# A change to a kernel

A Trainium2 kernel in Tile for eight cores. Each change is traced through the code before it is run; then its result is given, and at the end why.

## The inputs

From the reference program:

~~~python
kernel_name = 'mk_xattn_ffn_d1_seqx_r2_b9cb98'
~~~

The reference program's inputs, by name, type and shape, before any split over the cores:

~~~text
x: bfloat16 [16, 512, 512]
ctx_1024: bfloat16 [16, 120, 512]
L0_xattn_Wq: bfloat16 [512, 512]
L0_xattn_Wk: bfloat16 [512, 512]
L0_xattn_Wv: bfloat16 [512, 512]
L0_xattn_Wo: bfloat16 [512, 512]
L0_ffn_w_gate: bfloat16 [1536, 512]
L0_ffn_w_up: bfloat16 [1536, 512]
L0_ffn_w_down: bfloat16 [512, 1536]
~~~

## The kernel

This version passes the check below.

~~~python
import numpy as np
from concourse import mybir, bass
from concourse.libnrt import PhysicalAddress, logical_to_physical_core_id, get_dma_mask_from_physical
A = mybir.AluOpType
AF = mybir.ActivationFunctionType
AX = mybir.AxisListType
ET = mybir.EngineType
BF = mybir.dt.bfloat16
F32 = mybir.dt.float32
I16 = mybir.dt.int16
U16 = mybir.dt.uint16
G8 = [list(range(8))]
MESH = ("core_a", "core_b", "hbm")
QMAX = 32767.0
MAGIC = 12582912.0
SHIFT = 2.0 ** -66
def input_shard_spec():
    return {
        "x": (MESH, None, None),
        "ctx_1024": (MESH, None, None),
        "L0_ffn_w_gate": (MESH, None),
        "L0_ffn_w_up": (MESH, None),
        "L0_ffn_w_down": (MESH, None),
    }
def _consts():
    ident = np.eye(128, dtype=np.float32)
    J = np.zeros((128, 128), np.float32)
    for i in range(64):
        J[2 * i, 2 * i + 1] = -1.0
        J[2 * i + 1, 2 * i] = 1.0
    ones = np.full((128, 32), SHIFT, np.float32)
    inv = 10000.0 ** (-np.arange(0, 32, 2, dtype=np.float64) / 32)
    ang = np.arange(512)[None, :] * inv[(np.arange(128) % 32) // 2][:, None]
    parts = [ident, J.T, J, ones, np.cos(ang), np.sin(ang)]
    return np.concatenate(parts, 1).astype(mybir.dt.np(BF))
def kernel(tc, ins, outs):
    nc = tc.nc
    V, S, P, T = nc.vector, nc.scalar, nc.gpsimd, nc.tensor
    out = outs[0][:, :, :].flatten_outer_dims()
    with tc.sbuf_pool(name="mem", bufs=1) as mem, tc.sbuf_pool(name="small", bufs=1) as sm:
        _body(tc, nc, V, S, P, T, ins, out, mem, sm)
def _body(tc, nc, V, S, P, T, ins, out, mem, sm):
    uid = [0]
    def st(cols, dt=F32):
        uid[0] += 1
        return sm.tile([128, cols], dt, name="sc%d" % uid[0])
    def at(kb, shape, dt, name, bufs=1):
        return mem.tile(shape, dt, name=name, offset=int(kb * 1024), bufs=bufs)
    CW = 128 * 3 + 32 + 1024
    cst = at(0, [128, CW], BF, "cst")
    ident, JT, J, ones = cst[:, 0:128], cst[:, 128:256], cst[:, 256:384], cst[:, 384:416]
    cosT, sinT = cst[:, 416:928], cst[:, 928:1440]
    eps = sm.tile([128, 1], F32, name="eps")
    V.memset(eps[:], 1e-5)
    x1 = at(4, [128, 8, 512], BF, "x1")
    WgT = at(12, [128, 4, 1536], BF, "WgT")
    WuT = at(24, [128, 4, 1536], BF, "WuT")
    WdT = at(36, [128, 8, 12, 64], BF, "WdT")
    hT = at(48, [128, 4, 1024], BF, "hT")
    hmax = at(154, [128, 2, 512], BF, "hmax")
    def exchange(vals, nv, ppool, ptag, between=None, after=None):
        uid[0] += 1
        e = sm.tile([128, 8, nv], F32, name="ex%d" % uid[0])
        with tc.collective(replica_groups=G8, shared_outs=[e[:]], sems=1) as cc:
            (r,) = cc.sems
            inc = cc.remote_dma_broadcast_einops(e[:], vals[:], remote_sem=r, repeat="R p f -> S p R f")
            cc.wait_inc(r, inc, acquire=[e[:]])
        if between:
            between()
        m = st(nv, BF)
        V.tensor_reduce(out=m[:], in_=e[:].rearrange("p r f -> p f r"), axis=AX.X, op=A.max)
        pt = ppool.tile([128, 2, 512], F32, name="pex", tag=ptag)
        for j in range(nv):
            T.matmul(pt[:, 0, 128 * j:128 * j + 128], lhsT=m[:, j:j + 1].broadcast_to([128, 128]), rhs=ident, start=True, stop=True)
        if after:
            after()
        res = st(nv)
        V.tensor_reduce(out=res[:], in_=pt[:, 0, 0:128 * nv].rearrange("p (f n) -> p f n", f=nv), axis=AX.X, op=A.max)
        return res
    def ts(out_, in_, s1, op0, s2=None, op1=None):
        if op1 is None:
            V.tensor_scalar(out=out_, in0=in_, scalar1=s1, scalar2=None, op0=op0)
        else:
            V.tensor_scalar(out=out_, in0=in_, scalar1=s1, scalar2=s2, op0=op0, op1=op1)
    with tc.psum_pool(name="psa", bufs=2) as psa, tc.psum_pool(name="pso", bufs=4) as pso, \
            tc.manual_schedule(engines={ET.SP, ET.Pool}):
        S.preload_act_table_set("natural_log_exp_and_others")
        tab = nc.inline_tensor(_consts(), name="cst_table")
        xt = at(56, [128, 8, 512], BF, "xt")
        xl = ins["x"][:, :, :].flatten_outer_dims().rearrange("(t p) d -> p t d", p=128)
        cx = at(96, [128, 2, 512], BF, "cx")
        Wt = {n: at(kb, [128, 4, 512], BF, n) for n, kb in (("Wq", 80), ("Wk", 84), ("Wv", 88), ("Wo", 92))}
        wg = at(168, [128, 2, 512], BF, "wg")
        wu = at(170, [128, 2, 512], BF, "wu")
        wd = at(172, [128, 768], BF, "wd")
        def load_x(i):
            nc.sync.dma_start(out=xt[:, 2 * i:2 * i + 2, :], in_=xl[:, 2 * i:2 * i + 2, :])
        def load_w(n):
            nc.sync.dma_start(out=Wt[n][:], in_=ins["L0_xattn_" + n][:, :].rearrange("(k p) e -> p k e", p=128))
        load_x(0)
        nc.sync.dma_start(out=cst[:, 0:128], in_=tab[:, 0:128])
        load_x(1)
        nc.sync.dma_start(out=cx[0:120], in_=ins["ctx_1024"][:, :, :].rearrange("b s d -> s b d"))
        load_w("Wk")
        load_w("Wq")
        nc.sync.dma_start(out=cst[:, 128:CW], in_=tab[:, 128:CW])
        load_x(2)
        load_x(3)
        load_w("Wv")
        nc.sync.dma_start(out=wg[0:96], in_=ins["L0_ffn_w_gate"][:, :].rearrange("(a p) d -> p a d", p=96))
        nc.sync.dma_start(out=wu[0:96], in_=ins["L0_ffn_w_up"][:, :].rearrange("(a p) d -> p a d", p=96))
        for i in range(2):
            nc.sync.dma_start(out=wd[64 * i:64 * i + 64, :], in_=ins["L0_ffn_w_down"][:, 768 * i:768 * i + 768])
        load_w("Wo")
        def psA():
            return psa.tile([128, 2, 512], F32, name="pA", tag="a")
        def psW(shape, dt=F32):
            return pso.tile(shape, dt, name="pW", tag="w")
        warm1 = sm.tile([128, 1], BF, name="warm1")
        V.memset(warm1[:], 1.0)
        warm_in = at(148, [128, 512], BF, "warm_in")
        V.memset(warm_in[:], 0.0)
        def warm(p_, n):
            for _ in range(n):
                T.matmul(p_, lhsT=warm_in[:, 0:128], rhs=warm_in[:, 0:p_.shape[1]], start=True, stop=True)
        def stats(srcs, mv=None):
            uid[0] += 1
            bs = sm.tile([128, 2, 6], F32, name="bs%d" % uid[0])
            if mv is None:
                mv = sm.tile([128, 2, 2], F32, name="mv%d" % uid[0])
            for j in range(2):
                V.bn_stats(out=bs[:, j, :], in_=srcs[j])
            for j in range(2):
                V.bn_aggr(out=mv[:, j, :], in_=bs[:, j, :])
            nm, ln, rs = st(2), st(2), st(2)
            ts(nm[:], mv[:, :, 0], -1.0, A.mult)
            S.activation(out=ln[:], in_=mv[:, :, 1], func=AF.Ln, bias=eps[:, 0:1])
            S.activation(out=rs[:], in_=ln[:], func=AF.Exp, scale=-0.5)
            return nm, rs
        def apply_pool(src, dst, i, co):
            for j in range(2):
                P.tensor_scalar(out=dst[:, 2 * i + j, :], in0=src[:, 2 * i + j, :], scalar1=co[0][:, j:j + 1], scalar2=co[1][:, j:j + 1], op0=A.add, op1=A.mult)
        def apply(src, dst, i, co):
            for j in range(2):
                ts(dst[:, 2 * i + j, :], src[:, 2 * i + j, :], co[0][:, j:j + 1], A.add, co[1][:, j:j + 1], A.mult)
        def transpose_pair(src, i, dst, eng):
            pt = psW([128, 2, 4, 128], BF)
            for j in range(2):
                for k in range(4):
                    T.transpose(pt[:, j, k, :], src[:, 2 * i + j, 128 * k:128 * k + 128], ident)
            o_ = dst.rearrange("p k (j c) -> p j k c", j=2)
            if eng is S:
                S.activation(out=o_, in_=pt[:], func=AF.Copy)
            else:
                V.tensor_copy(out=o_, in_=pt[:])
        def xtile(i):
            return [xt[:, 2 * i + j, :] for j in range(2)]
        xn = at(64, [128, 8, 512], BF, "xn")
        xnT = [at(72 + 4 * b, [128, 4, 512], BF, "xnT%d" % b) for b in range(2)]
        cT = at(98, [128, 4, 2, 120], BF, "cT")
        kraw = at(54, [128, 4, 2, 120], BF, "kraw")
        k1 = at(100, [128, 4, 2, 120], BF, "k1")
        k2 = at(102, [128, 4, 2, 120], BF, "k2")
        krj = at(104, [128, 2, 4, 2, 120], BF, "krj")
        Vt = at(108, [128, 2, 512], BF, "Vt")
        t1 = [at(110 + 4 * b, [128, 4, 512], BF, "t1_%d" % b) for b in range(2)]
        t2 = [at(118 + 4 * b, [128, 4, 512], BF, "t2_%d" % b) for b in range(2)]
        def k_pair(mp):
            pk = psW([128, 2, 2, 120])
            for j in range(2):
                for k in range(4):
                    T.matmul(pk[:, j, :, :], lhsT=Wt["Wk"][:, k, 128 * (2 * mp + j):128 * (2 * mp + j) + 128], rhs=cT[:, k, :, :], start=k == 0, stop=k == 3)
            S.activation(out=kraw[:, 2 * mp:2 * mp + 2, :, :], in_=pk[:], func=AF.Copy)
        def k_rope(mp):
            for tb, dst in ((cosT, k1), (sinT, k2)):
                V.tensor_tensor(out=dst[:, 2 * mp:2 * mp + 2, :, :].rearrange("p m b c -> p (m b) c"), in0=kraw[:, 2 * mp:2 * mp + 2, :, :].rearrange("p m b c -> p (m b) c"), in1=tb[:, None, 0:120].broadcast_to([128, 4, 120]), op=A.mult)
        def k_merge(m):
            pk = psW([128, 2, 2, 120])
            T.matmul(pk[:, 0, :, :], lhsT=ident, rhs=k1[:, m, :, :], start=True, stop=False)
            T.matmul(pk[:, 0, :, :], lhsT=JT, rhs=k2[:, m, :, :], start=False, stop=True)
            T.matmul(pk[:, 1, :, :], lhsT=J, rhs=k1[:, m, :, :], start=True, stop=False)
            T.matmul(pk[:, 1, :, :], lhsT=ident, rhs=k2[:, m, :, :], start=False, stop=True)
            S.activation(out=krj[:, :, m, :, :], in_=pk[:], func=AF.Copy)
        def q_proj(b, m, eng):
            qb = at(126 + 4 * b + m, [128, 512], BF, "qb_%d%d" % (b, m))
            pq = psW([128, 512])
            for k in range(4):
                T.matmul(pq[:], lhsT=Wt["Wq"][:, k, 128 * m:128 * m + 128], rhs=xnT[b][:, k, :], start=k == 0, stop=k == 3)
            if eng is S:
                S.activation(out=qb[:], in_=pq[:], func=AF.Copy)
            else:
                V.tensor_copy(out=qb[:], in_=pq[:])
            V.tensor_tensor(out=t1[b][:, m, :], in0=qb[:], in1=cosT, op=A.mult)
            V.tensor_tensor(out=t2[b][:, m, :], in0=qb[:], in1=sinT, op=A.mult)
        wv_, qs_ = {}, {}
        def quant_scale(w, np_, nblk, n):
            wv = w[0:np_].rearrange("p a d -> p (a d)") if len(w.shape) == 3 else w[0:np_]
            wv_[n] = wv.rearrange("p (n c) -> p n c", c=32)
            am = sm.tile([128, nblk], F32, name=n + "am")
            V.tensor_reduce(out=am[0:np_], in_=wv_[n], axis=AX.X, op=A.max, apply_absolute_value=True)
            ts(am[0:np_], am[0:np_], 1.0 / 7.0, A.mult, 1e-12, A.max)
            ri = sm.tile([128, nblk], F32, name=n + "ri")
            V.reciprocal(out=ri[0:np_], in_=am[0:np_])
            qs_[n] = am, ri
        def quant_rows(np_, nblk, n):
            am, ri = qs_[n]
            q = at({"g": 48, "u": 50, "d": 52}[n], [128, nblk, 32], I16, "wq" + n)
            P.tensor_tensor(out=q[0:np_], in0=wv_[n], in1=ri[0:np_, :, None].broadcast_to([np_, nblk, 32]), op=A.mult)
            r = at({"g": 174, "u": 176, "d": 178}[n], [128, nblk, 32], BF, "wr" + n)
            P.tensor_tensor(out=r[0:np_], in0=q[0:np_], in1=am[0:np_, :, None].broadcast_to([np_, nblk, 32]), op=A.mult)
            return r
        def gather(dst, src, pat):
            with tc.collective(replica_groups=G8, shared_outs=[dst], sems=1) as cc:
                (r,) = cc.sems
                inc = cc.remote_dma_broadcast_einops(dst, src, remote_sem=r, repeat=pat)
                cc.wait_inc(r, inc, acquire=[dst])
        def gather_gu(r, dst, n):
            r = r[:].rearrange("p n c -> p (n c)").rearrange("p (a d) -> p a d", a=2)
            pt = psW([128, 4, 256], BF)
            for a in range(2):
                for k in range(4):
                    T.transpose(pt[:, k, 96 * a:96 * a + 96], r[0:96, a, 128 * k:128 * k + 128], ident[0:96, 0:96])
            wT = at({"g": 181.5, "u": 183}[n], [128, 4, 192], BF, "wT" + n)
            V.tensor_copy(out=wT[:], in_=pt[:, :, 0:192])
            gather(dst[:], wT[:], "R p k c -> S p k (R c)")
        def gather_d(r):
            r = r[:].rearrange("p n c -> p (n c)")
            pt = psW([128, 6, 2, 64], BF)
            for i in range(6):
                T.transpose(pt[:, i, :, :], r[:, 128 * i:128 * i + 128], ident)
            wT = at(180, [128, 12, 64], BF, "wTd")
            V.tensor_copy(out=wT[:].rearrange("p (h i) c -> p i h c", h=2), in_=pt[:])
            gather(WdT[:], wT[:], "R p i c -> S p R i c")
        attnT = [at(72 + 4 * b, [128, 4, 512], BF, "attnT%d" % b) for b in range(2)]
        scs, es = {}, {}
        def scores(b, g):
            sc = [psA() for _ in range(2)]
            for kk, tt, first in ((0, t1, True), (1, t2, False)):
                for r in range(4):
                    T.matmul(sc[r // 2][0:120, r % 2, :], lhsT=krj[32 * r:32 * r + 32, kk, g, b, :], rhs=tt[b][32 * r:32 * r + 32, g, :], start=first, stop=not first, tile_position=(32 * r, 0))
            scs[b, g] = sc
        def expo(b, g):
            es[b, g] = []
            for j in range(2):
                e = at(156, [128, 2, 512], BF, "e", 6)
                S.activation(out=e[0:120], in_=scs[b, g][j][0:120], func=AF.Exp, scale=32.0 ** -0.5)
                es[b, g].append(e)
        def pv_(b, g):
            Dp, Op = psW([128, 512]), psW([128, 512])
            for r in range(4):
                T.matmul(Dp[32 * r:32 * r + 32, :], lhsT=ones[0:120, :], rhs=es[b, g][r // 2][0:120, r % 2, :], start=True, stop=True, tile_position=(0, 32 * r))
            for r in range(4):
                h = 4 * g + r
                T.matmul(Op[32 * r:32 * r + 32, :], lhsT=Vt[0:120, b, 32 * h:32 * h + 32], rhs=es[b, g][r // 2][0:120, r % 2, :], start=True, stop=True, tile_position=(0, 32 * r))
            l = at(134, [128, 512], F32, "rD", 3)
            S.activation(out=l[:], in_=Dp[:], func=AF.Ln)
            rb = at(142, [128, 512], BF, "rDb", 3)
            S.activation(out=rb[:], in_=l[:], func=AF.Exp, scale=-1.0)
            V.tensor_tensor(out=attnT[b][:, g, :], in0=Op[:], in1=rb[:], op=A.mult)
        def safe_attention():
            tg = [at(162 + 2 * i, [128, 2, 512], BF, "sa_t%d" % i) for i in range(2)]
            kg, vg = at(166, [128, 2, 2, 120], BF, "sa_k"), at(167, [128, 2, 128], BF, "sa_v")
            with tc.For_i(0, 4) as g:
                one = bass.ds(g, 1)
                for b in range(2):
                    for i, tt in enumerate((t1, t2)):
                        P.tensor_copy(out=tg[i][:, b:b + 1, :], in_=tt[b][:, one, :])
                    P.tensor_copy(out=kg[:, b, :, :], in_=krj[:, b, one, :, :].rearrange("p o b c -> p (o b) c"))
                P.tensor_copy(out=vg[0:120], in_=Vt[0:120, :, bass.ds(128 * g, 128)])
                for b in range(2):
                    sc = [psA() for _ in range(2)]
                    for r in range(4):
                        for kk in range(2):
                            T.matmul(sc[r // 2][0:120, r % 2, :], lhsT=kg[32 * r:32 * r + 32, kk, b, :], rhs=tg[kk][32 * r:32 * r + 32, b, :], start=kk == 0, stop=kk == 1, tile_position=(32 * r, 0))
                    z, zm = at(64, [128, 4, 512], F32, "sa_z"), at(126, [128, 4, 512], F32, "sa_m")
                    for j in range(2):
                        S.activation(out=z[0:120, 2 * j:2 * j + 2, :], in_=sc[j][0:120], func=AF.Copy)
                    P.partition_all_reduce(zm[0:120], z[0:120], 120, bass.bass_isa.ReduceOp.max)
                    V.tensor_tensor(out=z[0:120], in0=z[0:120], in1=zm[0:120], op=A.subtract)
                    e_ = at(156, [128, 4, 512], BF, "sa_e")
                    S.activation(out=e_[0:120], in_=z[0:120], func=AF.Exp, scale=32.0 ** -0.5)
                    Dp, Op = psW([128, 512]), psW([128, 512])
                    for r in range(4):
                        T.matmul(Dp[32 * r:32 * r + 32, :], lhsT=ones[0:120, :], rhs=e_[0:120, r, :], start=True, stop=True, tile_position=(0, 32 * r))
                        T.matmul(Op[32 * r:32 * r + 32, :], lhsT=vg[0:120, b, 32 * r:32 * r + 32], rhs=e_[0:120, r, :], start=True, stop=True, tile_position=(0, 32 * r))
                    rd_ = at(160, [128, 512], F32, "sa_d")
                    V.reciprocal(out=rd_[:], in_=Dp[:])
                    V.tensor_tensor(out=attnT[b][:, one, :].rearrange("p o c -> p (o c)"), in0=Op[:], in1=rd_[:], op=A.mult)
        h_ = at(64, [128, 8, 512], BF, "h_")
        mv2 = sm.tile([128, 8, 2], F32, name="mv2")
        def project(i):
            for t in (2 * i, 2 * i + 1):
                po = psW([128, 512])
                for k in range(4):
                    T.matmul(po[:], lhsT=attnT[t // 4][:, k, 128 * (t % 4):128 * (t % 4) + 128], rhs=Wt["Wo"][:, k, :], start=k == 0, stop=k == 3)
                V.tensor_tensor(out=x1[:, t, :], in0=po[:], in1=xt[:, t, :], op=A.add)
            return stats([x1[:, t, :] for t in (2 * i, 2 * i + 1)], mv2[:, 2 * i:2 * i + 2, :])
        def project_part(po, i, ks):
            for j in range(2):
                t = 2 * i + j
                for k in ks:
                    if k == 0:
                        T.matmul(po[:, j, :], lhsT=ident, rhs=xt[:, t, :], start=True, stop=False)
                    T.matmul(po[:, j, :], lhsT=attnT[t // 4][:, k, 128 * (t % 4):128 * (t % 4) + 128], rhs=Wt["Wo"][:, k, :], start=False, stop=k == 3)
        def residual(po, i):
            S.activation(out=x1[:, 2 * i:2 * i + 2, :], in_=po[:], func=AF.Copy)
            return stats([po[:, j, :] for j in range(2)], mv2[:, 2 * i:2 * i + 2, :])
        def absmax(i, h_=h_):
            if i == 0:
                ts(hmax[:].bitcast(U16), h_[:, 0:2, :].bitcast(U16), 0x7fff, A.bitwise_and)
                return
            ab = at(150, [128, 2, 512], BF, "ab", 2)
            ts(ab[:].bitcast(U16), h_[:, 2 * i:2 * i + 2, :].bitcast(U16), 0x7fff, A.bitwise_and)
            V.tensor_tensor(out=hmax[:], in0=hmax[:], in1=ab[:], op=A.max)
        pw = psW([128, 512])
        warm(pw[:], 8)
        co = {0: stats(xtile(0))}
        pt = psW([128, 4, 256], BF)
        for b in range(2):
            for k in range(4):
                T.transpose(pt[:, k, 128 * b:128 * b + 120], cx[0:120, b, 128 * k:128 * k + 128], ident[0:120, 0:120])
        S.activation(out=cT[:], in_=pt[:].rearrange("p k (b c) -> p k b c", b=2)[:, :, :, 0:120], func=AF.Copy)
        apply(xt, xn, 0, co[0])
        co[1] = stats(xtile(1))
        pw = psW([128, 512])
        warm(pw[:], 2)
        transpose_pair(xn, 0, xnT[0][:, :, 0:256], V)
        k_pair(0)
        k_pair(1)
        apply(xt, xn, 1, co[1])
        k_rope(0)
        k_rope(1)
        transpose_pair(xn, 1, xnT[0][:, :, 256:512], V)
        q_proj(0, 0, S)
        k_merge(0)
        scores(0, 0)
        k_merge(1)
        q_proj(0, 1, S)
        expo(0, 0)
        k_merge(2)
        k_merge(3)
        co[2] = stats(xtile(2))
        scores(0, 1)
        expo(0, 1)
        q_proj(0, 2, S)
        for b in range(2):
            pv = psW([128, 512])
            for k in range(4):
                T.matmul(pv[0:120, :], lhsT=cT[:, k, b, :], rhs=Wt["Wv"][:, k, :], start=k == 0, stop=k == 3)
            S.activation(out=Vt[0:120, b, :], in_=pv[0:120, :], func=AF.Copy)
        apply(xt, xn, 2, co[2])
        pv_(0, 0)
        scores(0, 2)
        expo(0, 2)
        q_proj(0, 3, S)
        co[3] = stats(xtile(3))
        apply(xt, xn, 3, co[3])
        transpose_pair(xn, 2, xnT[1][:, :, 0:256], V)
        transpose_pair(xn, 3, xnT[1][:, :, 256:512], V)
        pv_(0, 1)
        scores(0, 3)
        expo(0, 3)
        q_proj(1, 0, V)
        quant_scale(wg, 96, 32, "g")
        rg = quant_rows(96, 32, "g")
        pv_(0, 2)
        scores(1, 0)
        expo(1, 0)
        q_proj(1, 1, V)
        quant_scale(wu, 96, 32, "u")
        P.tensor_scalar(out=Wt["Wo"][:], in0=Wt["Wo"][:], scalar1=SHIFT, scalar2=1.0, op0=A.mult, op1=A.mult)
        ru = quant_rows(96, 32, "u")
        quant_scale(wd, 128, 24, "d")
        rd = quant_rows(128, 24, "d")
        pv_(0, 3)
        gather_gu(rg, WgT, "g")
        scores(1, 1)
        expo(1, 1)
        q_proj(1, 2, V)
        co[0] = project(0)
        pv_(1, 0)
        scores(1, 2)
        expo(1, 2)
        q_proj(1, 3, V)
        gather_gu(ru, WuT, "u")
        apply(x1, h_, 0, co[0])
        co[1] = project(1)
        pv_(1, 1)
        scores(1, 3)
        expo(1, 3)
        absmax(0)
        transpose_pair(h_, 0, hT[:, :, 0:256], V)
        pv_(1, 2)
        apply(x1, h_, 1, co[1])
        gather_d(rd)
        absmax(1)
        po2, po3 = psA(), psA()
        pv_(1, 3)
        transpose_pair(h_, 1, hT[:, :, 256:512], V)
        project_part(po2, 2, [0, 1, 2])
        project_part(po3, 3, [0, 1, 2])
        project_part(po2, 2, [3])
        co[2] = residual(po2, 2)
        project_part(po3, 3, [3])
        co[3] = residual(po3, 3)
        apply(x1, h_, 2, co[2])
        transpose_pair(h_, 2, hT[:, :, 512:768], S)
        absmax(2)
        apply(x1, h_, 3, co[3])
        transpose_pair(h_, 3, hT[:, :, 768:1024], S)
        absmax(3)
        hm = st(1)
        def hmax_reduce():
            V.tensor_tensor(out=hmax[:, 0, :], in0=hmax[:, 0, :], in1=hmax[:, 1, :], op=A.max)
            V.tensor_reduce(out=hm[:], in_=hmax[:, 0, :], axis=AX.X, op=A.max)
        ok, okm, cnt = sm.tile([128, 8], F32, name="ok"), st(1, BF), sm.tile([1, 1], mybir.dt.int32, name="cnt")
        V.tensor_tensor(out=ok[:], in0=mv2[:, :, 1], in1=mv2[:, :, 1], op=A.is_equal)
        V.tensor_reduce(out=okm[:], in_=ok[:], axis=AX.X, op=A.min)
        pc = psW([1, 1])
        T.matmul(pc[:], lhsT=okm[:], rhs=warm1[:], start=True, stop=True)
        V.tensor_copy(out=cnt[:], in_=pc[:])
        hmax_reduce()
        good = nc.values_load(cnt[0:1, 0:1], min_val=0, max_val=128)
        with tc.If(good < 128):
            safe_attention()
            hh = at(64, [128, 8, 512], BF, "hh")
            for i in range(4):
                c_ = project(i)
                apply(x1, hh, i, c_)
                transpose_pair(hh, i, hT[:, :, 256 * i:256 * i + 256], S)
                absmax(i, hh)
            hmax_reduce()
    with tc.psum_pool(name="psf", bufs=4) as psf:
        S.activation(out=st(1)[:], in_=hm[:], func=AF.Silu)
        def busy(rhs, n):
            w_ = psf.tile([128, 2, 512], F32, name="warm", tag="f")
            for _ in range(n):
                T.matmul(w_[:, 0, 0:rhs.shape[1]], lhsT=ident, rhs=rhs, start=True, stop=True)
        busy(x1[:, 7, :], 4)
        M = exchange(hm, 1, psf, "f", after=lambda: busy(x1[:, 7, :], 10))
        sh, ish = st(1), st(1)
        ts(sh[:], M[:], 1.0 / QMAX, A.mult, 1e-12, A.max)
        V.reciprocal(out=ish[:], in_=sh[:])
        hq = [at(104 + 4 * i, [128, 4, 512], BF, "hq%d" % i) for i in range(2)]
        for i in range(2):
            for k in range(0, 4, 2):
                src = hT[:, k:k + 2, 512 * i:512 * i + 512]
                if i == 0:
                    ts(src.bitcast(I16), src, ish[:, 0:1], A.mult)
                else:
                    S.activation(out=src.bitcast(I16), in_=src, func=AF.Copy, scale=ish[:, 0:1])
                V.tensor_copy(out=hq[i][:, k:k + 2, :], in_=src.bitcast(I16))
        def proj(WT, it):
            p_ = psf.tile([128, 2, 512], F32, name="pf_", tag="f")
            for half in range(2):
                for k in range(4):
                    T.matmul(p_[:, half, :], lhsT=WT[:, k, 128 * it:128 * it + 128], rhs=hq[half][:, k, :], start=k == 0, stop=k == 3)
            return p_
        def fold(acc, src, op, first):
            if first:
                V.tensor_copy(out=acc[:], in_=src)
            else:
                V.tensor_tensor(out=acc[:], in0=acc[:], in1=src, op=op)
        def evac_pair(it, p_):
            return p_[:].rearrange("p a c -> p (a c)")
        Gt = at(56, [128, 12, 1024], BF, "Gt")
        Gi = Gt[:].bitcast(I16)
        Ut = at(80, [128, 12, 1024], BF, "Ut")
        Ui = Ut[:].bitcast(I16)
        gmx, gmn, smn = [at(112 + 2 * i, [128, 1024], BF, n) for i, n in enumerate(("gmx", "gmn", "smn"))]
        gv = sm.tile([128, 3, 2], F32, name="gv")
        def maxred(dst, src, op):
            n = 512
            while n > 128:
                V.tensor_tensor(out=src[:, 0:n], in0=src[:, 0:n], in1=src[:, n:2 * n], op=op)
                n //= 2
            V.tensor_reduce(out=dst, in_=src[:, 0:2 * n], axis=AX.X, op=op, negate=op == A.min)
        for it in range(12):
            pv_ = evac_pair(it, proj(WgT, it))
            S.activation(out=Gt[:, it, :], in_=pv_, func=AF.Copy)
            si = at(122, [128, 1024], BF, "sit", 3)
            S.activation(out=si[:], in_=pv_, func=AF.Silu, scale=sh[:, 0:1])
            if it < 11:
                fold(gmx, Gt[:, it, :], A.max, it == 0)
                fold(gmn, Gt[:, it, :], A.min, it == 0)
                fold(smn, si[:], A.min, it == 0)
            if it == 10:
                for j, (s_, o_) in enumerate(((gmx, A.max), (gmn, A.min), (smn, A.min))):
                    maxred(gv[:, j, 0:1], s_, o_)
            if it == 11:
                for j, (g_, o_) in enumerate(((Gt[:, it, :], A.max), (Gt[:, it, :], A.min), (si[:], A.min))):
                    s_ = (gmx, gmn, smn)[j]
                    V.tensor_tensor(out=s_[:, 0:512], in0=g_[:, 0:512], in1=g_[:, 512:1024], op=o_)
                    V.tensor_tensor(out=s_[:, 0:256], in0=s_[:, 0:256], in1=s_[:, 256:512], op=o_)
                    V.tensor_reduce(out=gv[:, j, 1:2], in_=s_[:, 0:256], axis=AX.X, op=o_, negate=o_ == A.min)
        with tc.manual_schedule(engines={ET.PE, ET.Activation, ET.DVE, ET.Pool}):
            S.activation(out=st(1)[:], in_=si[:, 0:1], func=AF.Sigmoid)
            gv2 = st(3)
            V.tensor_reduce(out=gv2[:], in_=gv[:], axis=AX.X, op=A.max)
            umx = at(118, [128, 1024], BF, "umx")
            ulast = sm.tile([128, 3], BF, name="ulast")
            def up_half(p_, it, half):
                for k in range(4):
                    T.matmul(p_[:, half, :], lhsT=WuT[:, k, 128 * it:128 * it + 128], rhs=hq[half][:, k, :], start=k == 0, stop=k == 3)
            def up(it):
                p_ = psf.tile([128, 2, 512], F32, name="pf_", tag="f")
                up_half(p_, it, 0)
                up_half(p_, it, 1)
                return p_
            def evac_up(it, p_):
                S.activation(out=Ut[:, it, :], in_=evac_pair(it, p_), func=AF.Copy)
            abu = {}
            def uabs(it):
                abu[it] = at(128, [128, 1024], BF, "abt", 3)
                ts(abu[it][:].bitcast(U16), Ut[:, it, :].bitcast(U16), 0x7fff, A.bitwise_and)
            def umax(it):
                fold(umx, abu[it][:], A.max, it == 0)
            def gate_q(it, eng):
                if eng is V:
                    ts(Gi[:, it, :], Gt[:, it, :], c1[:, 0:1], A.mult)
                else:
                    P.tensor_scalar(out=Gi[:, it, :], in0=Gt[:, it, :], scalar1=c1[:, 0:1], scalar2=1.0, op0=A.mult, op1=A.mult)
            sgs, sqs = {}, {}
            def gate_sig(it):
                sgs[it] = at(134, [128, 1024], BF, "sg_t", 3)
                S.activation(out=sgs[it][:], in_=Gi[:, it, :], func=AF.Sigmoid, scale=sg[:, 0:1])
            def gate_sq(it, eng):
                sqs[it] = at(152, [128, 1024], U16, "sqt", 6)
                if eng is V:
                    ts(sqs[it][:], sgs[it][:], 65536.0, A.mult)
                else:
                    P.tensor_scalar(out=sqs[it][:], in0=sgs[it][:], scalar1=65536.0, scalar2=1.0, op0=A.mult, op1=A.mult)
            prs = {}
            def gate_p(it):
                prs[it] = at(140, [128, 1024], BF, "prt", 6)
                V.tensor_tensor(out=prs[it][:], in0=Gi[:, it, :], in1=sqs[it][:], op=A.mult)
            def gate_2(it, eng=V):
                if eng is P:
                    P.tensor_scalar(out=Gi[:, it, :], in0=prs[it][:], scalar1=c2[:, 0:1], scalar2=1.0, op0=A.mult, op1=A.mult)
                    return
                ts(Gi[:, it, :], prs[it][:], c2[:, 0:1], A.mult)
            ps = {}
            ps[0] = up(0)
            evac_up(0, ps[0])
            ps[1] = up(1)
            evac_up(1, ps[1])
            p2 = psf.tile([128, 2, 512], F32, name="pf_", tag="f")
            up_half(p2, 2, 0)
            up_half(p2, 2, 1)
            ps[2] = p2
            GM = exchange(gv2, 3, psf, "f", between=lambda: (uabs(0), umax(0)))
            mg, sg, isg, c1 = st(1), st(1), st(1), st(1)
            V.scalar_tensor_tensor(out=mg[:], in0=GM[:, 0:1], scalar=GM[:, 1:2], in1=sh[:], op0=A.max, op1=A.mult)
            ts(sg[:], mg[:], 1.0 / QMAX, A.mult, 1e-12, A.max)
            V.reciprocal(out=isg[:], in_=sg[:])
            V.tensor_tensor(out=c1[:], in0=isg[:], in1=sh[:], op=A.mult)
            gate_q(0, V)
            mb, mi, ms, mu, mp = st(1, BF), st(1, I16), st(1, BF), st(1, U16), st(1, BF)
            V.tensor_copy(out=mb[:], in_=GM[:, 0:1])
            ts(mi[:], mb[:], c1[:, 0:1], A.mult)
            S.activation(out=ms[:], in_=mi[:], func=AF.Sigmoid, scale=sg[:, 0:1])
            gate_sig(0)
            gate_q(1, V)
            gate_q(2, P)
            gate_q(3, P)
            m2, t65, s2, is2, c2 = st(1), st(1), st(1), st(1), st(1)
            ts(t65[:], sg[:], 1.0 / 65536.0, A.mult)
            uabs(1)
            ts(mu[:], ms[:], 65536.0, A.mult)
            V.tensor_tensor(out=mp[:], in0=mi[:], in1=mu[:], op=A.mult)
            V.scalar_tensor_tensor(out=m2[:], in0=mp[:], scalar=t65[:, 0:1], in1=GM[:, 2:3], op0=A.mult, op1=A.max)
            ts(s2[:], m2[:], 1.0 / QMAX, A.mult, 1e-12, A.max)
            V.reciprocal(out=is2[:], in_=s2[:])
            V.tensor_tensor(out=c2[:], in0=is2[:], in1=t65[:], op=A.mult)
            umax(1)
            for i in range(2, 12):
                if i > 2:
                    ps[i] = up(i)
                evac_up(i, ps[i])
                gate_sig(i - 1)
                gate_sq(i - 2, V if i < 4 else P)
                if i + 2 < 12:
                    gate_q(i + 2, P)
                if 2 < i < 10:
                    gate_p(i - 3)
                if i < 11:
                    uabs(i)
                if 2 < i < 10:
                    gate_2(i - 3)
                if i < 11:
                    umax(i)
            V.tensor_tensor(out=umx[:, 0:512], in0=umx[:, 0:512], in1=umx[:, 512:1024], op=A.max)
            V.tensor_tensor(out=umx[:, 0:256], in0=umx[:, 0:256], in1=umx[:, 256:512], op=A.max)
            V.tensor_reduce(out=ulast[:, 2:3], in_=umx[:, 0:256], axis=AX.X, op=A.max)
            for half in range(2):
                V.tensor_reduce(out=ulast[:, half:half + 1], in_=ps[11][:, half, :], axis=AX.X, op=A.max, apply_absolute_value=True)
            um = st(1)
            V.tensor_reduce(out=um[:], in_=ulast[:], axis=AX.X, op=A.max)
            gate_sig(11)
            gate_sq(10, P)
            def rest():
                gate_p(7)
                gate_sq(11, V)
                gate_2(7)
                gate_p(8)
                gate_2(8)
            UM = exchange(um, 1, psf, "f", between=rest)
            su, isu, cu = st(1), st(1), st(1)
            V.tensor_tensor(out=su[:], in0=UM[:], in1=sh[:], op=A.mult)
            ts(su[:], su[:], 1.0 / QMAX, A.mult, 1e-12, A.max)
            V.reciprocal(out=isu[:], in_=su[:])
            V.tensor_tensor(out=cu[:], in0=isu[:], in1=sh[:], op=A.mult)
            omx = at(120, [128, 1024], BF, "omx")
            olast = sm.tile([128, 2], F32, name="olast")
            abo = {}
            def up_q(it, eng):
                if eng is V:
                    ts(Ui[:, it, :], Ut[:, it, :], cu[:, 0:1], A.mult)
                elif eng is S:
                    S.activation(out=Ui[:, it, :], in_=Ut[:, it, :], func=AF.Copy, scale=cu[:, 0:1])
                else:
                    P.tensor_scalar(out=Ui[:, it, :], in0=Ut[:, it, :], scalar1=cu[:, 0:1], scalar2=1.0, op0=A.mult, op1=A.mult)
            def prod(it, eng):
                eng.tensor_tensor(out=Ut[:, it, :], in0=Gi[:, it, :], in1=Ui[:, it, :], op=A.mult)
            def oabs(it, eng):
                abo[it] = at(122, [128, 1024], BF, "abo", 6)
                if eng is S:
                    S.activation(out=abo[it][:], in_=Ut[:, it, :], func=AF.Abs)
                else:
                    ts(abo[it][:].bitcast(U16), Ut[:, it, :].bitcast(U16), 0x7fff, A.bitwise_and)
            def ofold(it, first=False):
                fold(omx, abo[it][:], A.max, first)
            up_q(0, V)
            up_q(1, S)
            up_q(2, P)
            up_q(3, P)
            prod(0, V)
            gate_p(9)
            oabs(0, S)
            prod(1, V)
            gate_2(9, P)
            up_q(4, S)
            oabs(1, S)
            ofold(0, True)
            prod(2, V)
            up_q(5, P)
            gate_p(10)
            gate_2(10, P)
            oabs(2, S)
            ofold(1)
            prod(3, V)
            gate_p(11)
            up_q(6, P)
            gate_2(11, P)
            up_q(7, S)
            for it in range(4, 12):
                if it in (5, 6, 7, 8):
                    up_q(it + 3, P if it < 8 else S)
                oabs(it - 1, S if it < 11 else V)
                ofold(it - 2)
                prod(it, V)
            oabs(11, V)
            ofold(10)
            ofold(11)
            busy(abo[9][:, 0:512], 12)
            om = st(1)
            maxred(om[:], omx, A.max)
            OM = exchange(om, 1, psf, "f", after=lambda: busy(abo[11][:, 0:512], 12))
            s2u, so, iso, co = st(1), st(1), st(1), st(1)
            V.tensor_tensor(out=s2u[:], in0=s2[:], in1=su[:], op=A.mult)
            V.tensor_tensor(out=so[:], in0=OM[:], in1=s2u[:], op=A.mult)
            ts(so[:], so[:], 1.0 / QMAX, A.mult, 1e-12, A.max)
            V.reciprocal(out=iso[:], in_=so[:])
            V.tensor_tensor(out=co[:], in0=iso[:], in1=s2u[:], op=A.mult)
        NS = 11
        yt = [at(112 + t, [128, 512], BF, "y%d" % t) for t in range(8)]
        every = [at(kb, [128, 8, 512], BF, "ev%d" % t) for t, kb in enumerate((12, 20, 28, 48, 104, 160, 168, 176))]
        orow = out.rearrange("(r t p) d -> p r t d", r=8, p=128)
        parts = [(t, 0, 512) for t in range(5)] + [(t, lo, lo + 256) for t in range(5, 8) for lo in (0, 256)]
        for t, lo, hi in parts:
            tk = slice(128 * t, 128 * t + 128)
            if lo == 0:
                ts(Gi[:, :, tk], Ut[:, :, tk], co[:, 0:1], A.mult)
                V.tensor_copy(out=Ut[:, :, tk], in_=Gi[:, :, tk])
            pd = psf.tile([128, 2, 512], F32, name="pd", tag="f")
            for it in range(12):
                T.matmul(pd[:, 0, 0:hi - lo].rearrange("p (r c) -> p r c", c=64), lhsT=Ut[:, it, tk], rhs=WdT[:, lo // 64:hi // 64, it, :], start=it == 0, stop=it == 11)
            V.scalar_tensor_tensor(out=yt[t][:, lo:hi], in0=pd[:, 0, 0:hi - lo], scalar=so[:, 0:1], in1=x1[:, t, lo:hi], op0=A.mult, op1=A.add)
        def mask(a, b):
            return get_dma_mask_from_physical(a, b)
        def phys(lg, arm):
            return logical_to_physical_core_id(lg, arm.node_id_4, trn_type="TRN2")
        with tc.collective(replica_groups=G8, shared_outs=[e[:] for e in every], sems=NS) as cc:
            for arm in tc.SwitchCoreId([ET.Pool, ET.SP], n=256):
                me = arm.logical % 8
                first = arm.logical - me
                pd_ = phys(first, arm)
                pa_ = PhysicalAddress.from_phys(pd_)
                if me:
                    for n, (t, lo, hi) in enumerate(parts):
                        cc.remote_dma(every[t][:, me, lo:hi], yt[t][:, lo:hi], remote_sem=cc.sems[n], pid=pa_.pnc, routing_id=pa_.rid, dma_engine_mask=mask(arm.pa.phys, pd_))
                else:
                    cc.wait_entry_barrier(synchronizes=[e[:] for e in every])
                    tot = sum(bin(mask(phys(first + k, arm), pd_)).count("1") for k in range(1, 8))
                    for n, (t, lo, hi) in enumerate(parts):
                        nc.sync.dma_start(out=orow[:, 0, t, lo:hi], in_=yt[t][:, lo:hi])
                        cc.wait_inc(cc.sems[n], tot, acquire=[every[t][:, :, lo:hi]])
                        nc.sync.dma_start(out=orow[:, 1:8, t, lo:hi], in_=every[t][:, 1:8, lo:hi])
~~~

## The check

Each version is built for the chip and then run in the instruction-level simulator with its race detector on. The run must end, and the outputs must be finite and agree with the reference within bounds. A version can fail by a data race, a semaphore race, a deadlock, NaN or inf, wrong values, a read of memory that it has not written, or a refusal by the build. The simulator fills memory that was never written with NaN and refuses most reads of bytes that still belong to an earlier tile. Tile gives a tile its slot at its first write; tiles of one tag take their slots in the order in which the code first writes them, while other ready work may be reordered; a deadlock over slots is found when the kernel is built.

## Change 1, to the kernel above

~~~diff
--- before.py
+++ after.py
@@ -13,7 +13,9 @@
 MESH = ("core_a", "core_b", "hbm")
 QMAX = 32767.0
 MAGIC = 12582912.0
-SHIFT = 2.0 ** -66
+SHIFT = 2.0 ** -6
+SCALE = 32.0 ** -0.5
+SAFE = 82.0
 def input_shard_spec():
     return {
         "x": (MESH, None, None),
@@ -31,7 +33,8 @@
     ones = np.full((128, 32), SHIFT, np.float32)
     inv = 10000.0 ** (-np.arange(0, 32, 2, dtype=np.float64) / 32)
     ang = np.arange(512)[None, :] * inv[(np.arange(128) % 32) // 2][:, None]
-    parts = [ident, J.T, J, ones, np.cos(ang), np.sin(ang)]
+    heads = (np.arange(128)[:, None] // 32 == np.arange(4)[None, :]).astype(np.float32)
+    parts = [ident, J.T, J, ones, np.cos(ang), np.sin(ang), heads]
     return np.concatenate(parts, 1).astype(mybir.dt.np(BF))
 def kernel(tc, ins, outs):
     nc = tc.nc
@@ -46,10 +49,10 @@
         return sm.tile([128, cols], dt, name="sc%d" % uid[0])
     def at(kb, shape, dt, name, bufs=1):
         return mem.tile(shape, dt, name=name, offset=int(kb * 1024), bufs=bufs)
-    CW = 128 * 3 + 32 + 1024
+    CW = 128 * 3 + 32 + 1024 + 4
     cst = at(0, [128, CW], BF, "cst")
     ident, JT, J, ones = cst[:, 0:128], cst[:, 128:256], cst[:, 256:384], cst[:, 384:416]
-    cosT, sinT = cst[:, 416:928], cst[:, 928:1440]
+    cosT, sinT, heads = cst[:, 416:928], cst[:, 928:1440], cst[:, 1440:1444]
     eps = sm.tile([128, 1], F32, name="eps")
     V.memset(eps[:], 1e-5)
     x1 = at(4, [128, 8, 512], BF, "x1")
@@ -123,11 +126,10 @@
         def warm(p_, n):
             for _ in range(n):
                 T.matmul(p_, lhsT=warm_in[:, 0:128], rhs=warm_in[:, 0:p_.shape[1]], start=True, stop=True)
-        def stats(srcs, mv=None):
+        def stats(srcs):
             uid[0] += 1
             bs = sm.tile([128, 2, 6], F32, name="bs%d" % uid[0])
-            if mv is None:
-                mv = sm.tile([128, 2, 2], F32, name="mv%d" % uid[0])
+            mv = sm.tile([128, 2, 2], F32, name="mv%d" % uid[0])
             for j in range(2):
                 V.bn_stats(out=bs[:, j, :], in_=srcs[j])
             for j in range(2):
@@ -174,6 +176,48 @@
         def k_rope(mp):
             for tb, dst in ((cosT, k1), (sinT, k2)):
                 V.tensor_tensor(out=dst[:, 2 * mp:2 * mp + 2, :, :].rearrange("p m b c -> p (m b) c"), in0=kraw[:, 2 * mp:2 * mp + 2, :, :].rearrange("p m b c -> p (m b) c"), in1=tb[:, None, 0:120].broadcast_to([128, 4, 120]), op=A.mult)
+        def q_bound():
+            g = None
+            for n in range(3):
+                pg = psW([128, 4, 32])
+                for m in range(4):
+                    for k in range(1 if n else 4):
+                        for r in range(4):
+                            w_ = g[32 * r:32 * r + 32, m, :] if n else Wt["Wq"][:, k, 128 * m + 32 * r:128 * m + 32 * r + 32]
+                            T.matmul(pg[32 * r:32 * r + 32, m, :], lhsT=w_, rhs=w_, start=k == 0, stop=n > 0 or k == 3, tile_position=(32 * r if n else 0, 32 * r))
+                if n < 2:
+                    g = sm.tile([128, 4, 32], BF, name="gram%d" % n)
+                    S.activation(out=g[:], in_=pg[:], func=AF.Copy)
+            rs, rm, rM = st(4), st(1, BF), st(1)
+            V.tensor_reduce(out=rs[:], in_=pg[:], axis=AX.X, op=A.add, apply_absolute_value=True)
+            V.tensor_reduce(out=rm[:], in_=rs[:], axis=AX.X, op=A.max)
+            pm = psW([128, 128])
+            T.matmul(pm[:], lhsT=rm[:, 0:1].broadcast_to([128, 128]), rhs=ident, start=True, stop=True)
+            V.tensor_reduce(out=rM[:], in_=pm[:], axis=AX.X, op=A.max)
+            return rM
+        ksq = at(145, [128, 4, 2, 120], BF, "ksq")
+        ksc = sm.tile([128, 2], F32, name="ksc")
+        def k_square(mp):
+            kr = kraw[:, 2 * mp:2 * mp + 2, :, :].rearrange("p m b c -> p (m b c)")
+            P.tensor_tensor(out=ksq[:, 2 * mp:2 * mp + 2, :, :].rearrange("p m b c -> p (m b c)"), in0=kr, in1=kr, op=A.mult)
+        def k_scale(rM):
+            pk = psW([128, 2, 4, 4])
+            for b in range(2):
+                for m in range(4):
+                    T.matmul(pk[0:120, b, m, :], lhsT=ksq[:, m, b, :], rhs=heads, start=True, stop=True)
+            kk, k4 = st(2), st(2)
+            V.tensor_reduce(out=kk[0:120], in_=pk[0:120].rearrange("p b m h -> p b (m h)"), axis=AX.X, op=A.max)
+            ts(kk[0:120], kk[0:120], 1e4, A.min)
+            V.tensor_tensor(out=kk[0:120], in0=kk[0:120], in1=kk[0:120], op=A.mult)
+            V.scalar_tensor_tensor(out=k4[0:120], in0=kk[0:120], scalar=rM[0:120, 0:1], in1=kk[0:120], op0=A.mult, op1=A.mult)
+            ts(ksc[0:120], k4[0:120], (SAFE * SAFE / 16.0) ** 4, A.is_le, SCALE, A.mult)
+        def k_count():
+            kok, cnt = st(2, BF), sm.tile([1, 1], mybir.dt.int32, name="cnt")
+            ts(kok[0:120], ksc[0:120], 0.0, A.is_gt)
+            pc = psW([1, 2])
+            T.matmul(pc[:], lhsT=warm1[0:120], rhs=kok[0:120], start=True, stop=True)
+            V.tensor_reduce(out=cnt[:], in_=pc[:], axis=AX.X, op=A.min)
+            return nc.values_load(cnt[0:1, 0:1], min_val=0, max_val=120)
         def k_merge(m):
             pk = psW([128, 2, 2, 120])
             T.matmul(pk[:, 0, :, :], lhsT=ident, rhs=k1[:, m, :, :], start=True, stop=False)
@@ -243,7 +287,7 @@
             es[b, g] = []
             for j in range(2):
                 e = at(156, [128, 2, 512], BF, "e", 6)
-                S.activation(out=e[0:120], in_=scs[b, g][j][0:120], func=AF.Exp, scale=32.0 ** -0.5)
+                S.activation(out=e[0:120], in_=scs[b, g][j][0:120], func=AF.Exp, scale=ksc[0:120, b:b + 1])
                 es[b, g].append(e)
         def pv_(b, g):
             Dp, Op = psW([128, 512]), psW([128, 512])
@@ -278,7 +322,7 @@
                     P.partition_all_reduce(zm[0:120], z[0:120], 120, bass.bass_isa.ReduceOp.max)
                     V.tensor_tensor(out=z[0:120], in0=z[0:120], in1=zm[0:120], op=A.subtract)
                     e_ = at(156, [128, 4, 512], BF, "sa_e")
-                    S.activation(out=e_[0:120], in_=z[0:120], func=AF.Exp, scale=32.0 ** -0.5)
+                    S.activation(out=e_[0:120], in_=z[0:120], func=AF.Exp, scale=SCALE)
                     Dp, Op = psW([128, 512]), psW([128, 512])
                     for r in range(4):
                         T.matmul(Dp[32 * r:32 * r + 32, :], lhsT=ones[0:120, :], rhs=e_[0:120, r, :], start=True, stop=True, tile_position=(0, 32 * r))
@@ -287,14 +331,13 @@
                     V.reciprocal(out=rd_[:], in_=Dp[:])
                     V.tensor_tensor(out=attnT[b][:, one, :].rearrange("p o c -> p (o c)"), in0=Op[:], in1=rd_[:], op=A.mult)
         h_ = at(64, [128, 8, 512], BF, "h_")
-        mv2 = sm.tile([128, 8, 2], F32, name="mv2")
         def project(i):
             for t in (2 * i, 2 * i + 1):
                 po = psW([128, 512])
                 for k in range(4):
                     T.matmul(po[:], lhsT=attnT[t // 4][:, k, 128 * (t % 4):128 * (t % 4) + 128], rhs=Wt["Wo"][:, k, :], start=k == 0, stop=k == 3)
                 V.tensor_tensor(out=x1[:, t, :], in0=po[:], in1=xt[:, t, :], op=A.add)
-            return stats([x1[:, t, :] for t in (2 * i, 2 * i + 1)], mv2[:, 2 * i:2 * i + 2, :])
+            return stats([x1[:, t, :] for t in (2 * i, 2 * i + 1)])
         def project_part(po, i, ks):
             for j in range(2):
                 t = 2 * i + j
@@ -304,7 +347,7 @@
                     T.matmul(po[:, j, :], lhsT=attnT[t // 4][:, k, 128 * (t % 4):128 * (t % 4) + 128], rhs=Wt["Wo"][:, k, :], start=False, stop=k == 3)
         def residual(po, i):
             S.activation(out=x1[:, 2 * i:2 * i + 2, :], in_=po[:], func=AF.Copy)
-            return stats([po[:, j, :] for j in range(2)], mv2[:, 2 * i:2 * i + 2, :])
+            return stats([po[:, j, :] for j in range(2)])
         def absmax(i, h_=h_):
             if i == 0:
                 ts(hmax[:].bitcast(U16), h_[:, 0:2, :].bitcast(U16), 0x7fff, A.bitwise_and)
@@ -327,11 +370,15 @@
         transpose_pair(xn, 0, xnT[0][:, :, 0:256], V)
         k_pair(0)
         k_pair(1)
+        k_square(0)
+        k_square(1)
         apply(xt, xn, 1, co[1])
         k_rope(0)
         k_rope(1)
         transpose_pair(xn, 1, xnT[0][:, :, 256:512], V)
+        rM = q_bound()
         q_proj(0, 0, S)
+        k_scale(rM)
         k_merge(0)
         scores(0, 0)
         k_merge(1)
@@ -347,7 +394,7 @@
             pv = psW([128, 512])
             for k in range(4):
                 T.matmul(pv[0:120, :], lhsT=cT[:, k, b, :], rhs=Wt["Wv"][:, k, :], start=k == 0, stop=k == 3)
-            S.activation(out=Vt[0:120, b, :], in_=pv[0:120, :], func=AF.Copy)
+            S.activation(out=Vt[0:120, b, :], in_=pv[0:120, :], func=AF.Copy, scale=SHIFT)
         apply(xt, xn, 2, co[2])
         pv_(0, 0)
         scores(0, 2)
@@ -360,6 +407,7 @@
         pv_(0, 1)
         scores(0, 3)
         expo(0, 3)
+        good = k_count()
         q_proj(1, 0, V)
         quant_scale(wg, 96, 32, "g")
         rg = quant_rows(96, 32, "g")
@@ -368,7 +416,6 @@
         expo(1, 0)
         q_proj(1, 1, V)
         quant_scale(wu, 96, 32, "u")
-        P.tensor_scalar(out=Wt["Wo"][:], in0=Wt["Wo"][:], scalar1=SHIFT, scalar2=1.0, op0=A.mult, op1=A.mult)
         ru = quant_rows(96, 32, "u")
         quant_scale(wd, 128, 24, "d")
         rd = quant_rows(128, 24, "d")
@@ -413,15 +460,8 @@
         def hmax_reduce():
             V.tensor_tensor(out=hmax[:, 0, :], in0=hmax[:, 0, :], in1=hmax[:, 1, :], op=A.max)
             V.tensor_reduce(out=hm[:], in_=hmax[:, 0, :], axis=AX.X, op=A.max)
-        ok, okm, cnt = sm.tile([128, 8], F32, name="ok"), st(1, BF), sm.tile([1, 1], mybir.dt.int32, name="cnt")
-        V.tensor_tensor(out=ok[:], in0=mv2[:, :, 1], in1=mv2[:, :, 1], op=A.is_equal)
-        V.tensor_reduce(out=okm[:], in_=ok[:], axis=AX.X, op=A.min)
-        pc = psW([1, 1])
-        T.matmul(pc[:], lhsT=okm[:], rhs=warm1[:], start=True, stop=True)
-        V.tensor_copy(out=cnt[:], in_=pc[:])
         hmax_reduce()
-        good = nc.values_load(cnt[0:1, 0:1], min_val=0, max_val=128)
-        with tc.If(good < 128):
+        with tc.If(good < 120):
             safe_attention()
             hh = at(64, [128, 8, 512], BF, "hh")
             for i in range(4):
~~~

### Trace

1. The diff, in order.
 - Constants: `SHIFT` goes from 2^-66 to 2^-6; `SCALE` and `SAFE` are new.
 - `_consts`: four `heads` columns are added; `CW` becomes 1444.
 - `stats`: loses its `mv` argument; `mv2` goes.
 - `q_bound`: new PSUM tiles under tag "w" (`pg` three times, then `pm`), and `gram0`, `gram1`, `rs`, `rm`, `rM`.
 - `ksq` at 145 KB, `ksc`, `k_square` on Pool, `k_scale` and `k_count` (tag "w", `cnt`).
 - `expo`: its scale becomes the pointer `ksc[0:120, b:b + 1]`.
 - `safe_attention`: the same scale under a name.
 - Calls are placed in the main sequence; `Vt` gains `scale=SHIFT`; the Pool scaling of `Wo` goes.
 - The NaN count (`ok`, `okm`, `pc`) goes; `values_load` moves earlier; the `If` compares with 120.

2. Constant table. The widths are 384+32+512+512+4 = 1444, equal to `CW`. That is 2888 bytes from 0, below `x1` at 4096. `tab[:, 128:CW]` loads `heads` with the rest. The array `heads` is [128,4] with p//32 == column, and `cst[:, 1440:1444]` matches it.

3. SHIFT algebra. Is the normalisation still balanced? Earlier, `Dp` carried SHIFT, so attnT carried 1/SHIFT, and `Wo` took SHIFT back. Now `Dp` carries 2^-6 through `ones` and `Op` carries 2^-6 through `Vt`, so the ratio has no factor and `Wo` stays raw. `safe_attention` reads the same `ones` and `Vt`, and `project` reads raw `Wo`. Both paths balance. 2^-6 is exact in bf16.

4. `stats`. Each call makes its own `mv%d` from a fresh uid. `bn_aggr` writes both j, and the later reads use only that tile. No reader of `mv2` remains.

5. `q_bound`, n=0. `lhsT` and `rhs` are `Wq[:, k, 32 cols]`, K=128, M=32, N=32, with the output at partitions 32r and tile (0,32r). For m=0, r=0 the group runs k=0 (start) to k=3 (stop). m=1 then starts and clears bits over bank × quadrant 0, but m=0's group is already closed. No two groups are open in one quadrant, since the other r lie in other quadrants. At m=3, k=3, r=3 all 128 partitions × 128 columns are written before the ACT copy into `gram0`.

6. `q_bound`, n=1 and 2. `g[32r:32r+32, m, :]` is K=32 at row 32r, with the output at partition 32r and tile (32r,32r), one matmul each with start. Position and start partitions agree. Four different row tiles write one bank: is this a PSUM conflict? The Trainium skill's PSUM page quotes AWS that different row tiles may not access one bank at once, yet what it measures as a collision is within one bank × quadrant, and it says a bank in each partition is a separate RAM. Here row tile r always goes to quadrant r, so two row tiles never share a partition. Within one quadrant, m=0..3 come from the same row tile in queue order. The quoted sentence remains a risk, but the partitions are disjoint.

7. Rest of `q_bound`. `rs` is an fp32 add with absolute value over 32 columns of PSUM, one tensor input. `rm` is bf16 from a max. The `pm` matmul broadcasts `rm` against `ident`, so out[i,n] = rm[n], a full [128,128], and the max gives `rM` on every partition. Every byte read was written.

8. `ksq`. It takes 4·2·120·2 = 1920 bytes from 145 KB, ending at 146.875. `rDb` has three 1 KB slots from 142, ending at 145; `warm_in` starts at 148. `prt` (140 to 152) is written in the later phase, after `ksq`'s last reader. `k_square` multiplies SBUF bf16 on Pool, legal there. `kraw` at 54 lies under `hT`, but hT's first write follows the kraw readers through the tracked dependency.

9. `k_scale`. `ksq[:, m, b, :]` is [128,120] and `heads` [128,4], so the output `pk[0:120, b, m, :]` holds per-head squared norms. All 2·4 blocks are written, and the reduce gives kk [120,2]. Clipped and squared, then (kk²·rM)·kk² = rM·kk⁴. Is the exponent right? pg after n=2 is G⁴, whose row sums bound λ⁴. Normalised rows have norm² ≤ 512, so the scaled score² ≤ 16·λ·kk, and the test λ⁴kk⁴ ≤ (SAFE²/16)⁴ matches. Bf16 rounding only shifts the limit slightly. At score 82, exp is about 4e35 and 120 of them over 64 is about 8e35, finite in bf16 and fp32. The accurate range of Ln is not stated in the Trainium skill; ordinary draws sit far inside.

10. Failed bound. `ksc` becomes 0, so exp gives 1 and nothing is infinite. `good` falls under 120 and the safe branch recomputes with `SCALE` from untouched `krj`, `t1`, `t2`. Either branch computes the same function.

11. Partial partitions. `ksc`, `kk`, `k4` and `kok` are written and read only at 0:120, and so is the `expo` pointer. `pc` is [1,2] with K=120 from `warm1[0:120]`. The reduce uses min into int32, not an accumulation, so a low-precision check has no sum to object to; counts up to 120 are exact.

12. Slots of tag "w", four buffers. The first-write order is pg0, pg1, pg2, pm, q_proj's pq, k_scale's pk, k_merge. Each is drained by ACT or DVE without needing a later "w" tile: pg0 by `gram0`, pg1 by `gram1`, pg2 by `rs`, pm by `rM`, pk by `kk`. k_scale's pk waits for ksq, which comes from Pool's first instructions. No cycle appears. `scores(0, 0)` holds both "a" slots until `expo(0, 0)`, which needs `ksc`, and none of ksc's sources need an "a" slot.

13. Moved `values_load`. Pool and SP keep program order. Pool's order is k_square, the load of cnt, then quant work. cnt depends on ksc and PE/DVE work, never on later Pool work such as `rg`. SP issues all its loads earlier. The removed Pool op on `Wo` leaves its load as the producer, and PE reads of `Wo` still depend on that DMA. `good` lives until the `If`; the handling of that register is Tile's and not printed.

14. Small space. Two grams of 256 bytes and a handful of tiny tiles are added; `mem` reaches 184.5 KB, well under 208 KB. Names are distinct: "cnt" is now created once, inside `k_count`, called once.

15. Weighing. No certain fault was found. The riskiest access is the diagonal write `tile_position=(32 * r if n else 0, 32 * r)` into one bank, closed by the output `pg[32 * r:32 * r + 32, m, :]` keeping each row tile in its own quadrant. Next is the early `values_load`, whose inputs need nothing later on Pool. The forecast is a pass.

Verdict before the run: it passes the check (chance of passing: 77 in 100).

### Result

The version passed the check.

## Why change 1 passed

A near version produced NaN or inf:

~~~text
concourse.bass_interp.WorkerFailure: Worker process crashed during simulation: 1 (exit code 1), 2 (exit code 1), 3 (exit code 1), 4 (exit code 1), 5 (exit code 1), 6 (exit code 1), 7 (exit code 1), 8 (exit code 1)
Worker 1 raised bass_rust.NonfiniteError: dt.float32@pA_274_set:[[1024, 120], [1, 1024]]_acted has 122880 nonfinite elements, 100%
(The other workers' errors are in this exception's `raised`, and on stderr.)
~~~

From that version to this one (the hunks that bear on the fault; 9 others are left out):

~~~diff
--- before.py
+++ after.py
@@ -14,5 +14,7 @@
 QMAX = 32767.0
 MAGIC = 12582912.0
-SHIFT = 2.0 ** -66
+SHIFT = 2.0 ** -6
+SCALE = 32.0 ** -0.5
+SAFE = 82.0
 def input_shard_spec():
     return {
@@ -47,12 +50,10 @@
     def at(kb, shape, dt, name, bufs=1):
         return mem.tile(shape, dt, name=name, offset=int(kb * 1024), bufs=bufs)
-    CW = 128 * 3 + 32 + 1024
+    CW = 128 * 3 + 32 + 1024 + 4
     cst = at(0, [128, CW], BF, "cst")
     ident, JT, J, ones = cst[:, 0:128], cst[:, 128:256], cst[:, 256:384], cst[:, 384:416]
-    cosT, sinT = cst[:, 416:928], cst[:, 928:1440]
+    cosT, sinT, heads = cst[:, 416:928], cst[:, 928:1440], cst[:, 1440:1444]
     eps = sm.tile([128, 1], F32, name="eps")
     V.memset(eps[:], 1e-5)
-    tb_ = sm.tile([128, 1], F32, name="tb_")
-    V.memset(tb_[:], 100.0)
     x1 = at(4, [128, 8, 512], BF, "x1")
     WgT = at(12, [128, 4, 1536], BF, "WgT")
@@ -177,4 +177,46 @@
             for tb, dst in ((cosT, k1), (sinT, k2)):
                 V.tensor_tensor(out=dst[:, 2 * mp:2 * mp + 2, :, :].rearrange("p m b c -> p (m b) c"), in0=kraw[:, 2 * mp:2 * mp + 2, :, :].rearrange("p m b c -> p (m b) c"), in1=tb[:, None, 0:120].broadcast_to([128, 4, 120]), op=A.mult)
+        def q_bound():
+            g = None
+            for n in range(3):
+                pg = psW([128, 4, 32])
+                for m in range(4):
+                    for k in range(1 if n else 4):
+                        for r in range(4):
+                            w_ = g[32 * r:32 * r + 32, m, :] if n else Wt["Wq"][:, k, 128 * m + 32 * r:128 * m + 32 * r + 32]
+                            T.matmul(pg[32 * r:32 * r + 32, m, :], lhsT=w_, rhs=w_, start=k == 0, stop=n > 0 or k == 3, tile_position=(32 * r if n else 0, 32 * r))
+                if n < 2:
+                    g = sm.tile([128, 4, 32], BF, name="gram%d" % n)
+                    S.activation(out=g[:], in_=pg[:], func=AF.Copy)
+            rs, rm, rM = st(4), st(1, BF), st(1)
+            V.tensor_reduce(out=rs[:], in_=pg[:], axis=AX.X, op=A.add, apply_absolute_value=True)
+            V.tensor_reduce(out=rm[:], in_=rs[:], axis=AX.X, op=A.max)
+            pm = psW([128, 128])
+            T.matmul(pm[:], lhsT=rm[:, 0:1].broadcast_to([128, 128]), rhs=ident, start=True, stop=True)
+            V.tensor_reduce(out=rM[:], in_=pm[:], axis=AX.X, op=A.max)
+            return rM
+        ksq = at(145, [128, 4, 2, 120], BF, "ksq")
+        ksc = sm.tile([128, 2], F32, name="ksc")
+        def k_square(mp):
+            kr = kraw[:, 2 * mp:2 * mp + 2, :, :].rearrange("p m b c -> p (m b c)")
+            P.tensor_tensor(out=ksq[:, 2 * mp:2 * mp + 2, :, :].rearrange("p m b c -> p (m b c)"), in0=kr, in1=kr, op=A.mult)
+        def k_scale(rM):
+            pk = psW([128, 2, 4, 4])
+            for b in range(2):
+                for m in range(4):
+                    T.matmul(pk[0:120, b, m, :], lhsT=ksq[:, m, b, :], rhs=heads, start=True, stop=True)
+            kk, k4 = st(2), st(2)
+            V.tensor_reduce(out=kk[0:120], in_=pk[0:120].rearrange("p b m h -> p b (m h)"), axis=AX.X, op=A.max)
+            ts(kk[0:120], kk[0:120], 1e4, A.min)
+            V.tensor_tensor(out=kk[0:120], in0=kk[0:120], in1=kk[0:120], op=A.mult)
+            V.scalar_tensor_tensor(out=k4[0:120], in0=kk[0:120], scalar=rM[0:120, 0:1], in1=kk[0:120], op0=A.mult, op1=A.mult)
+            ts(ksc[0:120], k4[0:120], (SAFE * SAFE / 16.0) ** 4, A.is_le, SCALE, A.mult)
+        def k_count():
+            kok, cnt = st(2, BF), sm.tile([1, 1], mybir.dt.int32, name="cnt")
+            ts(kok[0:120], ksc[0:120], 0.0, A.is_gt)
+            pc = psW([1, 2])
+            T.matmul(pc[:], lhsT=warm1[0:120], rhs=kok[0:120], start=True, stop=True)
+            V.tensor_reduce(out=cnt[:], in_=pc[:], axis=AX.X, op=A.min)
+            return nc.values_load(cnt[0:1, 0:1], min_val=0, max_val=120)
         def k_merge(m):
             pk = psW([128, 2, 2, 120])
@@ -246,5 +288,5 @@
             for j in range(2):
                 e = at(156, [128, 2, 512], BF, "e", 6)
-                S.activation(out=e[0:120], in_=scs[b, g][j][0:120], func=AF.Exp, scale=32.0 ** -0.5, bias=tb_[0:120, 0:1])
+                S.activation(out=e[0:120], in_=scs[b, g][j][0:120], func=AF.Exp, scale=ksc[0:120, b:b + 1])
                 es[b, g].append(e)
         def pv_(b, g):
@@ -330,9 +371,13 @@
         k_pair(0)
         k_pair(1)
+        k_square(0)
+        k_square(1)
         apply(xt, xn, 1, co[1])
         k_rope(0)
         k_rope(1)
         transpose_pair(xn, 1, xnT[0][:, :, 256:512], V)
+        rM = q_bound()
         q_proj(0, 0, S)
+        k_scale(rM)
         k_merge(0)
         scores(0, 0)
@@ -416,13 +461,6 @@
             V.tensor_tensor(out=hmax[:, 0, :], in0=hmax[:, 0, :], in1=hmax[:, 1, :], op=A.max)
             V.tensor_reduce(out=hm[:], in_=hmax[:, 0, :], axis=AX.X, op=A.max)
-        ok, okm, cnt = sm.tile([128, 8], F32, name="ok"), st(1, BF), sm.tile([1, 1], mybir.dt.int32, name="cnt")
-        V.tensor_tensor(out=ok[:], in0=mv2[:, :, 1], in1=mv2[:, :, 1], op=A.is_equal)
-        V.tensor_reduce(out=okm[:], in_=ok[:], axis=AX.X, op=A.min)
-        pc = psW([1, 1])
-        T.matmul(pc[:], lhsT=okm[:], rhs=warm1[:], start=True, stop=True)
-        V.tensor_copy(out=cnt[:], in_=pc[:])
         hmax_reduce()
-        good = nc.values_load(cnt[0:1, 0:1], min_val=0, max_val=128)
-        with tc.If(good < 128):
+        with tc.If(good < 120):
             safe_attention()
             hh = at(64, [128, 8, 512], BF, "hh")
~~~

The likeliest break was an exponential leaving fp32's finite range, because `expo` subtracts no row maximum. The code bounds it beforehand: `ts(ksc[0:120], k4[0:120], (SAFE * SAFE / 16.0) ** 4, A.is_le, SCALE, A.mult)` yields `SCALE` when the norm bound keeps a scaled score within 82, and 0 otherwise. Then `scale=ksc[0:120, b:b + 1]` gives at most about e^82 ≈ 4e35, or exactly 1. Sums of 120 terms times 2^-6 reach about 8e35, still finite.

The near version's `expo` added `bias=tb_[0:120, 0:1]`, which `V.memset(tb_[:], 100.0)` set to 100. With scores near zero the result is about e^100 ≈ 2.7e43, above fp32's largest value of about 3.4e38. The message fits: the activated view of a `pA` tile, 120 × 1024 = 122880 elements, 100% non-finite. The simulator stopped at that activation, so the later count over `mv2` and `safe_attention()` could not rescue the run.

The deciding rule comes from the message: a non-finite value that an activation produces fails, even if a fallback would replace it. This version removes the bias and chooses the fallback from `ksc`, which is computed before the exponential. The kernel before the change also has no bias in `expo` and passes without the guard, so removing the bias accounts for the cure on these inputs; the runs do not show the guard to be needed. Which arm of `If` the drawn inputs took is not shown.

The trace in hindsight. The forecast was right. Step 9 covers the kind of fault that the message reports: the fourth-power test matches a score limit of 82, and e^82 with its 120-term sum stays finite; step 10 covers the zero scale. The pass settles, for the simulator, the diagonal tiles of step 6, the slots of step 12 and the early load of step 13. It leaves step 6's chip question open: AWS's sentence forbids different row tiles in one bank, while the measured collision is per bank × quadrant. Step 13 rested on unprinted handling of the register. Step 9 passed over `1e4, A.min`, which could accept a larger norm if `rM` fell below about 3e-6; not run.

To carry over. When a kernel's overflow fallback is triggered by non-finite values, check whether the simulator already refuses them; a guard computed before the exponential, with its bound recomputed against fp32's range, avoids that failure.
